# A change to a kernel

A Trainium2 kernel in raw Bass. Each change is traced through the code before it is run; then its result is given, and at the end why.

## The inputs

From the reference program:

~~~python
kernel_name = 'mk_gnn_preln_d1_gnn_r8_0f360e'
_drawn_inputs = setup_inputs
def setup_inputs(seed: int=0):
    np.random.seed(seed)
    _w = jnp.asarray
    def _rec_inputs():
        import jax
        import jax.numpy as jnp
        _gk = jax.random.key(seed)
        x = -0.0009044 + 1 * jax.random.normal(jax.random.fold_in(_gk, 1), (12500, 16), jnp.float32)
        src = jax.random.randint(jax.random.fold_in(_gk, 2), (400000,), 0, 12500, jnp.int32)
        dst = jnp.minimum((12500 * jax.random.uniform(jax.random.fold_in(_gk, 3), (400000,)) ** 2.0).astype(jnp.int32), 99999)
        _o = jnp.argsort(dst, stable=True)
        src = src[_o]
        dst = dst[_o]
        edge_attr_64 = -2.32664e-05 + 0.999985 * jax.random.normal(jax.random.fold_in(_gk, 12), (400000, 64), jnp.float32)
        edge_weight1 = jax.random.uniform(jax.random.fold_in(_gk, 13), (400000, 1), jnp.float32, 0.0, 1)
        return (x, src, dst, edge_attr_64, edge_weight1)
    x, src, dst, edge_attr_64, edge_weight1 = _rec_inputs()
    def _L0_gnn_setup():
        import jax, jax.numpy as jnp
        import numpy as np
        N_NODES = 12500
        N_EDGES = 800000
        H = 16
        RF_DIM = 64
        key = jax.random.key(seed)
        ks = jax.random.split(key, 7)
        feat = jax.random.normal(ks[0], (N_NODES, H), dtype=jnp.float32)
        review_feat = jax.random.normal(ks[1], (N_EDGES, RF_DIM), dtype=jnp.float32)
        edge_w = jax.random.uniform(ks[2], (N_EDGES, 1), dtype=jnp.float32)
        src_idx = jax.random.randint(ks[3], (N_EDGES,), 0, N_NODES, dtype=jnp.int32)
        dst_idx = jax.random.randint(ks[4], (N_EDGES,), 0, N_NODES, dtype=jnp.int32)
        b1 = float(np.sqrt(6.0 / (H + H)))
        W_node = jax.random.uniform(ks[5], (H, H), minval=-b1, maxval=b1, dtype=jnp.float32)
        b2 = float(np.sqrt(6.0 / (H + RF_DIM)))
        W_review = jax.random.uniform(ks[6], (H, RF_DIM), minval=-b2, maxval=b2, dtype=jnp.float32)
        return {'feat': feat, 'review_feat': review_feat, 'edge_w': edge_w, 'src_idx': src_idx, 'dst_idx': dst_idx, 'W_node': W_node, 'W_review': W_review}
    _L0_gnn_all = _L0_gnn_setup()
    _L0_gnn_in = {k: v for k, v in _L0_gnn_all.items() if k in ('W_node', 'W_review')}
    del _L0_gnn_all
    return {'x': x, 'src': src, 'dst': dst, 'edge_attr_64': edge_attr_64, 'edge_weight1': edge_weight1, 'L0_gnn_W_node': _L0_gnn_in['W_node'], 'L0_gnn_W_review': _L0_gnn_in['W_review']}
def setup_inputs(seed=0):
    import zlib
    import numpy as np
    out = dict(_drawn_inputs(seed))
    spreads = {}
    factors = {}
    for name, (base, spread) in spreads.items():
        noise = np.random.default_rng([zlib.crc32(name.encode()), seed]).standard_normal(out[name].shape)
        drawn = base * np.exp(spread * noise) if base else spread * noise
        out[name] = jnp.asarray(drawn.astype(out[name].dtype))
    for name, factor in factors.items():
        out[name] = (out[name] * factor).astype(out[name].dtype)
    return out
~~~

## The kernel

This version passes the check below. Parts that the changes do not touch are left out, as marked.

~~~python
from contextlib import ExitStack
import concourse.bass as bass
from concourse import mybir
ALU = mybir.AluOpType
ACT = mybir.ActivationFunctionType
AX = mybir.AxisListType
F32 = mybir.dt.float32
I32 = mybir.dt.int32
F16 = mybir.dt.float16
U8 = mybir.dt.uint8
P = 128
J = 5
GROUP = J * P
WINDOW = 64
EPS = 1e-5
BANK = 512
LISTS = 125
CHUNK = 25 * P
GATHERED = 10
SORTED = 15
GROUPS = LISTS // J
CHUNKS = 98
NA = 4
LOW = NA * P
STEPS = 16
RANKS = P // STEPS
WIDTH = (4, 6, 7, 7, 7, 8, 8, 8, 8, 8, 8, 8, 7, 7, 6, 5)
BACK = (12.0, 10.0, 12.0, 13.0, 12.0, 14.5, 15.0, 15.5, 16.25, 17.5, 17.0, 16.5, 15.0, 16.0, 14.0, 13.0)
WIDEST = 8
# ... lines 30 to 32 left out
ROUNDS_SRC = 12
# ... lines 34 to 37 left out
BLOCKS = STEPS // 2
COLS = 2 * RANKS
HOT = COLS * LISTS + 4
SCALE = 8192.0
ROUNDER = float(3 << 22)
RS = 5
RP = 8
RH = 4
SUMS = [[]] + [list(range(25 * (x - 1) // 15, 25 * x // 15)) for x in range(1, STEPS)]
# ... lines 47 to 65 left out
):
    N, H = x.shape
    E, R = edge_attr.shape
    F = R + H
    FS = R + 2 * H
    C = LISTS
    NP = N // C
    TILES = E // P
    NG = TILES // J
    NQ = GATHERED * GROUPS
    NSG = SORTED * GROUPS
    QT = GATHERED * LISTS
    NPAD = CHUNKS * P
# ... lines 79 to 81 left out
    low_dram = nc.dram_tensor("low_dram", (1, SORTED * P * LISTS + 4), F16, kind="Internal").ap()
    base_dram = nc.dram_tensor("base_dram", (2, NG), F32, kind="Internal").ap()
    BLOCK = 32
    QB = NPAD // (4 * BLOCK)
    ROUNDS = 7
    RB = QB // ROUNDS
# ... lines 88 to 98 left out
    with ExitStack() as ctx:
        def sb(name, shape, dt=F32):
            return ctx.enter_context(nc.sbuf_tensor(name, shape, dt))
        def sem(name):
            return ctx.enter_context(nc.semaphore(name))
# ... lines 104 to 106 left out
        rel_t = sb("rel_t", [P, TILES])
# ... lines 108 to 110 left out
        digit0 = sb("digit0", [C, SORTED, P], F16)
        digit_now = sb("digit_now", [C, SORTED, P], F16)
        table = sb("table", [P, 2, CHUNKS, H], F16)
        ident = sb("ident", [P, P])
        mask = sb("mask", [C, WIDEST, P], U8)
        low_all = sb("low_all", [P, 2, HOT], F16)
        big = sb("big", [P, 2 * NA * HOT // 2 + P * H])
        masked = sb("masked", [C, RANKS, FOLD, H])
# ... lines 119 to 126 stand in the diff
        beyond = big[0:C, NA * HOT:NA * HOT + SORTED * P].rearrange("p (u j) -> p u j", j=P)
        x_blocks = big[:, at:at + QB * H].rearrange("p (k f) -> p k f", f=H)
        out_sb = big[:, at + QB * H:at + 2 * QB * H].rearrange("p (k f) -> p k f", f=H)
        turned_back = big[:, NA * HOT:NA * HOT + 2 * RB * BLOCK].rearrange("p (i k f) -> p i k f", i=2, f=BLOCK)
        assert at + 2 * QB * H <= NA * HOT
        key_a = src_f[:, GATHERED * P:].rearrange("p (u j) -> p u j", j=P)
        by_rank_raw = sb("by_rank", [P, LISTS * H])
# ... lines 134 to 140 stand in the diff
        sel_s = mid[:, RS * J * FS:RS * J * (FS + WINDOW)].rearrange("p (s j w) -> p s j w", s=RS, w=WINDOW)
        hit_s = mid[:, RS * J * (FS + WINDOW):].bitcast(F16).rearrange("p (s j w) -> p s j w", s=RS, w=WINDOW)
# ... lines 143 to 148 stand in the diff
        perm_raw = sb("perm", [P, RS * P * (J + 1) // 2])
        perm = perm_raw[:].bitcast(F16).rearrange("p (s e q) -> p s e q", s=RS, q=J + 1)
        h_rows = perm_raw[:, 0:CHUNKS * H]
        iota_i = sel_p[:, 0, 0:2, :].rearrange("p j w -> p (j w)").bitcast(I32)
# ... lines 153 to 155 left out
        iota = sb("iota", [P, P])
        edge_no = sb("edge_no", [P, P, J + 1], F16)
        own_i = sb("own_i", [P, NA], I32)
        own = sb("own", [P, NA])
        digit = sb("digit", [P, WIDEST], F16)
        width_row = sb("width_row", [P, P])
        top_row = sb("top_row", [P, P])
        zeros = sb("zeros", [P, H])
        ones = sb("ones", [P, P])
# ... lines 165 to 171 stand in the diff
        turn = sb("turn", [P, 8])
        turn_i = sb("turn_i", [1, 1], I32)
        count_p = sb("count_p", [P, 1])
        count_s = sb("count_s", [P, 1])
        h_only = sb("h_only", [P, 1])
        found = [ctx.enter_context(nc.psum_tensor(f"found{i}", [P, 2 * BANK], F32)) for i in range(2)]
        seg = [ctx.enter_context(nc.psum_tensor(f"seg{i}", [P, BANK], F32)) for i in range(2)]
        edge_h = [ctx.enter_context(nc.psum_tensor(f"edge_h{i}", [P, BANK], F32)) for i in range(2)]
        HP = J * 2 * H
        turn_bank = [found[0][:, 0:BANK], found[0][:, BANK:2 * BANK], found[1][:, 0:BANK], found[1][:, BANK:2 * BANK]]
# ... lines 182 to 187 stand in the diff
        made = sem("made")
        zeros_made = sem("zeros_made")
# ... lines 190 to 195 left out
        h_stored = sem("h_stored")
        h_second = sem("h_second")
        h_back = sem("h_back")
        src_float = sem("src_float")
        rel_done = sem("rel_done")
        span_done = sem("span_done")
        span_out = sem("span_out")
        span_in = sem("span_in")
        pos_done = sem("pos_done")
        low_done = sem("low_done")
        turned = sem("turned")
        placed = sem("placed")
        low_stored = sem("low_stored")
        w_scaled = sem("w_scaled")
        w_placed = sem("w_placed")
        pass_open = sem("pass_open")
        begun_sp, begun_pool, begun_act, begun_dve, begun_pe = [sem(f"begun_{e}") for e in ("sp", "pool", "act", "dve", "pe")]
        next_step = sem("next_step")
        NEXT = 20
        top_done = sem("top_done")
        table_done = sem("table_done")
        low_in = [sem("low_in0"), sem("low_in1")]
        hot_in = sem("hot_in")
# ... lines 219 to 240 left out
        over_found = sem("over_found")
        over_all = sem("over_all")
        reach_done = sem("reach_done")
# ... lines 244 to 248 left out
        block = ctx.enter_context(nc.Block())
        PARTS = 4
# ... lines 251 to 262 stand in the diff
        def groups_unsorted(x):
            return SUMS[x + 1] if x + 1 < STEPS else []
# ... lines 265 to 274 left out
        def passes_on(eng):
            eng.wait_ge(reach_done, 1)
            return eng.value_load(reach_i[0:1, 0:1], min_val=1, max_val=ROUNDS_SRC * (N // WINDOW + 1))
# ... lines 278 to 284 stand in the diff
            sp.dma_start(w_rows[:, R:F], w_node).then_inc(w_in, 16)
            sp.dma_start(w_rows[:, F:FS], w_node).then_inc(w_in, 16)
            sp.wait_ge(zeros_made, 1)
            for i in range(2):
                sp.dma_start(h_ext[i * NPAD + N:(i + 1) * NPAD, :], zeros[0:NPAD - N, :]).then_inc(h_second, 16)
            sp.dma_start(low_dram[:, SORTED * P * LISTS:], zeros[0:1, 0:2].bitcast(F16)).then_inc(low_stored, 16)
# ... lines 291 to 300 stand in the diff
            def load_low(u, b, slot):
                nc.sync.dma_start(low_all[:, slot, :], low_dram[:, bass.ds(u * (P * LISTS) + b * (COLS * LISTS), HOT)].to_broadcast([P, HOT])
                             ).then_inc(low_in[slot], 16)
            def load_s(u, g):
                rows = edge_attr[bass.ds((u + GATHERED) * (LISTS * P) + g * GROUP, GROUP), :]
                sp.dma_start(vals_s[:, g % RS, :, 0:R], rows.rearrange("(j e) f -> e j f", j=J)).then_inc(ea_s[g % RS], 16)
            def load_p(q, slot):
                rows = edge_attr[bass.ds(q * GROUP, GROUP), :]
                sp.dma_start(vals_p[:, slot, :, 0:R], rows.rearrange("(j e) f -> e j f", j=J)).then_inc(ea_p[slot], 16)
            end = sp.alloc_register("end_sp")
            sp.reg_mov(end, 1 << 20)
            with sp.Fori(0, end) as ps:
                sp.wait_ge(pass_open, ps + 1)
                sp.sem_inc(begun_sp, 1)
                roll = sp.value_load(turn_i[0:1, 0:1], min_val=0, max_val=ROUNDS_SRC - 1)
                sp.dma_start(h_rows.rearrange("p (k f) -> p k f", f=H),
# ... lines 317 to 332 stand in the diff
                    load_p(q + RP, x % RP)
                def sums_s(u, g):
                    sp.wait_ge(summed_s, ps * NSG + u * GROUPS + g + 1)
                    sp.sem_inc(begun_sp, 1)
# ... lines 337 to 353 left out
                for dram, place in by_blocks(x, x_blocks, 0, QB):
                    sp.dma_start(place, dram).then_inc(x_again, 16)
# ... lines 356 to 360 left out
                            sums_s(SORTED - 1, g)
                sp.wait_ge(reach_done, ps + 1)
# ... lines 363 to 372 stand in the diff
                sp.wait_ge(out_done, high_round)
                for dram, place in by_blocks(out, out_sb, low_round * RB, high_round * RB):
                    sp.dma_start(dram, place).then_inc(out_stored, 16)
# ... lines 376 to 378 left out
        def _(pool):
# ... lines 380 to 382 left out
            nc.gpsimd.affine_select(out=h_only[:], in_=h_only[:], compare_op=ALU.is_ge, fill=0.0, base=-R,
                                    pattern=[[0, 1]], channel_multiplier=1)
# ... lines 385 to 391 stand in the diff
                nc.gpsimd.memset(back_row[:, x * RANKS:(x + 1) * RANKS], float(BACK[x]))
            nc.gpsimd.memset(turn[:], 0.0)
# ... lines 394 to 396 left out
            nc.gpsimd.memset(turn_i[:], 0)
            nc.gpsimd.memset(w_cols[:], 0.0)
# ... lines 399 to 410 stand in the diff
                        pool.sem_inc(begun_pool, 1)
                    for j in range(J):
# ... lines 413 to 416 left out
                pool.wait_ge(reach_done, ps + 1)
                pool.sem_inc(begun_pool, 1)
                pool.reg_load(end, reach_i[0:1, 0:1])
# ... lines 420 to 428 stand in the diff
            act.wait_ge(made, 1)
# ... lines 430 to 438 stand in the diff
            act.wait_ge(turned, FIRST_W + 1)
            nc.scalar.copy(w_cols[:, 0:H], turn_bank[FIRST_W % 4][0:FS, 0:H]).then_inc(placed, 1)
            for i, (k, m) in enumerate(rank_parts):
                n = FIRST_POS + i
                act.wait_ge(turned, n + 1)
                nc.scalar.copy(pos_t[:, k:k + m, :, 0:J],
# ... lines 445 to 460 stand in the diff
            act.reg_mov(end, 1 << 20)
            with act.Fori(0, end) as ps:
                def weigh(sel, hit, tile):
                    for j in range(J):
                        last = nc.scalar.activation(sel[:, j, :], hit[:, j, :], ACT.Copy, scale=wgt_t[:, bass.ds(tile + j, 1)])
# ... lines 466 to 469 left out
                def sel_of_s(u, g):
                    act.wait_ge(hit_s_in, ps * NSG + u * GROUPS + g + 1)
                    weigh(sel_s[:, g % RS], hit_s[:, g % RS], u * LISTS + (QT + g * J)).then_inc(sel_s_in, 1)
                def place_h(u, g):
                    act.wait_ge(unsorted, ps * NSG + u * GROUPS + SUMS[step_of(g)][-1] + 1)
                    nc.scalar.copy(vals_s[:, g % RS, :, R:FS],
                                   edge_of(g).rearrange("p (q f) -> p q f", f=2 * H)).then_inc(h_placed, 1)
                def round_ranks(u):
                    for i in range(2):
                        act.wait_ge(ranks_turned, ps * (2 * SORTED) + u * 2 + i + 1)
# ... lines 480 to 487 stand in the diff
                    sel_of_p(step + 2, step + 2)
                    if step + 2 >= STEPS:
# ... lines 490 to 492 left out
                with act.Fori(0, SORTED - 1) as t:
                    for step in range(STEPS):
                        for g in SUMS[step]:
                            place_h(t, g)
                        sel_of_p((t + 1) * STEPS + (step + 2), step + 2)
                        for g in groups_ahead(step):
# ... lines 499 to 505 stand in the diff
                    if step + 2 < STEPS:
                        for g in groups_ahead(step):
                            sel_of_s(SORTED - 1, g)
                act.wait_ge(reach_done, ps + 1)
                act.sem_inc(begun_act, 1)
                act.reg_load(end, reach_i[0:1, 0:1])
        @block.vector
        def _(dve):
            steps = [0]
            def link(ins):
                steps[0] += 1
                ins.then_inc(chain, 1)
                dve.wait_ge(chain, steps[0])
            dve.sem_inc(pass_open, 1)
            dve.wait_ge(x_in, 16)
            link(nc.vector.tensor_reduce(stat[:, 0, :], x_sb, AX.X, ALU.add))
            link(nc.vector.tensor_scalar(stat[:, 1, :], stat[:, 0, :], 1.0 / H, None, ALU.mult))
            link(nc.vector.tensor_tensor(xc, x_sb, stat[:, 1, :].unsqueeze(2).to_broadcast([C, NP, H]), ALU.subtract))
# ... lines 524 to 550 stand in the diff
                away = width // 2
                while away:
# ... lines 553 to 559 left out
                    link(nc.vector.tensor_tensor(new_hi, old[:, :, 0:away], old_hi, ALU.max))
                    here, there = there, here
# ... lines 562 to 567 stand in the diff
            link(nc.vector.tensor_scalar(start_row, start_row, ROUNDER, None, ALU.add))
            link(nc.vector.tensor_scalar(start_row, start_row, ROUNDER, None, ALU.subtract))
# ... lines 570 to 575 stand in the diff
            link(nc.vector.tensor_scalar(reach[:, 1:2], reach[:, 0:1], 1.0 / WINDOW, 0.5 / WINDOW - 0.5, ALU.mult, ALU.add))
# ... lines 577 to 607 stand in the diff
                def make_hot(u, x):
                    b = x // 2 + 1
                    if x % 2 == 0:
                        ahead = ps * (SORTED * BLOCKS // 2 * 16) + u * (BLOCKS // 2 * 16) + (b // 2 * 16 + 16)
                        dve.wait_ge(low_in[b % 2], ahead)
                        hot_column(b % 2, 0)
                        hot_column(b % 2, 1)
                    else:
                        hot_column(b % 2, 2)
                        hot_column(b % 2, 3).then_inc(hot_in, 1)
# ... lines 618 to 653 left out
                def make_perm(u, g):
                    nc.vector.tensor_tensor(perm[:, g % RS], edge_no[:],
                                            pos_t[:, bass.ds(u, 1), g, :].to_broadcast([P, P, J + 1]),
                                            ALU.is_equal).then_inc(perm_in, 1)
                def add_p(q, x, before):
                    base = dve.value_load(base_row[0:1, bass.ds(q, 1)], min_val=0, max_val=N)
# ... lines 660 to 664 left out
                def add_s(u, g, before):
                    base = dve.value_load(base_row[0:1, bass.ds(u * GROUPS + (NQ + g), 1)], min_val=0, max_val=N)
# ... lines 667 to 669 left out
                    nc.vector.scalar_tensor_tensor(out=window, in0=seg_s(g),
                                                   scalar=count_s[0:FS, 0:1], in1=window, op0=ALU.mult, op1=ALU.add).then_inc(acc_step, 1)
                def split_ranks(u):
                    for i in range(2):
                        dve.wait_ge(ranks_turned, ps * (2 * SORTED) + u * 2 + i + 1)
                        dve.wait_ge(rank_top, ps * (2 * SORTED) + u * 2 + i + 1)
                        fs = slice(i * HALF_F, (i + 1) * HALF_F)
# ... lines 677 to 685 stand in the diff
                mark(0)
                for step in range(STEPS):
# ... lines 688 to 750 left out
                def after(ins):
                    nxt[0] += 1
                    ins.then_inc(next_step, 1)
# ... lines 754 to 759 stand in the diff
                            dve.sem_inc(begun_dve, 1)
                        if step - 1 < REST:
# ... lines 762 to 798 stand in the diff
                        after(nc.vector.tensor_scalar(rel_t[:], rel_t[:], turn[:, 3:4], None, ALU.subtract))
                dve.wait_ge(acc_step, ps * NG + NG + 1)
# ... lines 801 to 805 left out
                dve.sem_inc(pass_open, 1)
                dve.wait_ge(reach_done, ps + 1)
# ... lines 808 to 820 left out
        def _(pe):
            pe.wait_ge(ident_done, 1)
            turns = [0]
            def turn_blocks(tiles):
                n = turns[0]
                turns[0] += 1
                if n >= 4:
                    pe.wait_ge(placed, n - 3)
# ... lines 829 to 840 stand in the diff
            pe.wait_ge(w_scaled, 1)
            pe.wait_ge(placed, FIRST_W - 3)
            nc.tensor.transpose(turn_bank[FIRST_W % 4][0:FS, 0:H], w_rows[:], ident[0:H, 0:H]).then_inc(turned, 1)
            turns[0] += 1
            pe.wait_ge(pos_done, 1)
            for k, m in rank_parts:
                turn_blocks([key_b[:, k + q, :] for q in range(m)])
# ... lines 848 to 853 stand in the diff
            with pe.Fori(0, end) as ps:
                def look_up(u, x):
                    if x % 2 == 0:
                        pe.wait_ge(hot_in, ps * (SORTED * BLOCKS) + u * BLOCKS + (x // 2 + 1))
# ... lines 858 to 862 left out
                    for r in range(RANKS):
# ... lines 864 to 866 left out
                        for a in range(NA):
                            for part in range(2):
                                rows = table[:, part, first + a:first + a + NA * (WIDTH[x] - 1) + 1:NA, :]
                                last = nc.tensor.matmul(found[x % 2][:, r * P:r * P + n], hot[:, x // 2 % 2, a, col:col + P], rows,
                                                        start=(a == 0 and part == 0), stop=(a == NA - 1 and part == 1), skip_group_check=True)
                    last.then_inc(found_in, 1)
                def turn_ranks(u):
                    for i in range(2):
                        pe.wait_ge(chosen, ps * (SORTED * STEPS) + u * STEPS + STEPS)
                        for f in range(HALF_F):
                            last = nc.tensor.transpose(found[i][:, f * P:f * P + C], found_h[:, :, i * HALF_F + f], ident[0:C, 0:C])
# ... lines 878 to 973 left out
~~~

## The check

Each version is built for the chip and then run in the instruction-level simulator with its race detector on. The run must end, and the outputs must be finite and agree with the reference within bounds. A version can fail by a data race, a semaphore race, a deadlock, NaN or inf, wrong values, a read of memory that it has not written, or a refusal by the build. The simulator fills memory that was never written with NaN and refuses most reads of bytes that still belong to an earlier tile.

## Change 1, to the kernel above

~~~diff
--- before.py
+++ after.py
@@ -119,8 +119,8 @@
         hot = big[:, 0:NA * HOT].bitcast(F16).rearrange("p (k a n) -> p k a n", k=2, a=NA)
         found_h = big[0:C, NA * HOT:NA * HOT + P * H].rearrange("p (j f) -> p j f", f=H)
         src_f = big[0:C, 0:CHUNK]
-        dst_f = big[0:C, CHUNK:2 * CHUNK]
-        wgt_f = big[0:C, 2 * CHUNK:3 * CHUNK]
+        wgt_f = big[0:C, CHUNK:2 * CHUNK]
+        dst_f = big[0:C, 2 * CHUNK:3 * CHUNK]
         src_i = src_f.bitcast(I32)
         dst_i = dst_f.bitcast(I32)
         at = NA * HOT // 2
@@ -134,7 +134,6 @@
         by_rank = by_rank_raw[:].bitcast(F16).rearrange("p (i f l) -> p i f l", i=2, f=H)
         key_b = by_rank_raw[0:C, 0:SORTED * P].rearrange("p (u j) -> p u j", j=P)
         node = wgt_f[:, 0:SORTED * P].rearrange("p (u j) -> p u j", j=P)
-        temp = dst_f[:, 0:SORTED * P].rearrange("p (u j) -> p u j", j=P)
         low_sb = by_rank_raw[:, 0:SORTED * LISTS // 2 + 1].bitcast(F16)[:, 0:SORTED * LISTS].rearrange("p (u l) -> p u l", l=LISTS)
         mid = sb("mid", [P, RS * J * (FS + WINDOW + WINDOW // 2)])
         vals_s = mid[:, 0:RS * J * FS].rearrange("p (s j f) -> p s j f", s=RS, f=FS)
@@ -143,6 +142,8 @@
         x_sb = mid[0:C, 0:NP * H].rearrange("p (i f) -> p i f", f=H)
         xc = mid[0:C, NP * H:2 * NP * H].rearrange("p (i f) -> p i f", f=H)
         sq = mid[0:C, 2 * NP * H:3 * NP * H].rearrange("p (i f) -> p i f", f=H)
+        temp = mid[0:C, 0:SORTED * P].rearrange("p (u j) -> p u j", j=P)
+        span_row = mid[0:1, RS * J * FS:RS * J * FS + 2 * NG].rearrange("p (k g) -> p k g", k=2)
         vals_p = sb("vals_p", [P, RP, J, F])
         sel_p = sb("sel_p", [P, RH, J, WINDOW])
         hit_p = sb("hit_p", [P, RH, J, WINDOW], F16)
@@ -165,7 +166,6 @@
         w_rows = sb("w_rows", [H, FS])
         w_cols = sb("w_cols", [FS, BLOCK])
         span = sb("span", [C, 3, J])
-        span_row = low_all[0:1].rearrange("p k n -> p (k n)").bitcast(F32)[:, 0:2 * NG].rearrange("p (k g) -> p k g", k=2)
         reach = sb("reach", [1, 4])
         reach_i = sb("reach_i", [1, 1], I32)
         over = sb("over", [P, 2])
@@ -182,6 +182,9 @@
         result = turn_bank + [edge_h[0][:], edge_h[1][:], seg[0][:]]
         x_in = sem("x_in")
         src_in = sem("src_in")
+        rest_in = sem("rest_in")
+        rows_made = sem("rows_made")
+        digits_made = sem("digits_made")
         dst_in = sem("dst_in")
         wgt_in = sem("wgt_in")
         w_in = sem("w_in")
@@ -251,12 +254,12 @@
         idx_parts = [(k, min(PARTS, GATHERED - k)) for k in range(0, GATHERED, PARTS)]
         tile_parts = [(k, min(PARTS, 25 - k)) for k in range(0, 25, PARTS)]
         rank_parts = [(k, min(PARTS, SORTED - k)) for k in range(0, SORTED, PARTS)]
-        FIRST_REL = len(idx_parts)
-        FIRST_WGT = FIRST_REL + len(tile_parts)
+        FIRST_WGT = len(idx_parts)
         FIRST_W = FIRST_WGT + len(tile_parts)
         FIRST_POS = FIRST_W + 1
         FIRST_LOW = FIRST_POS + len(rank_parts)
-        TURNS = FIRST_LOW + len(rank_parts)
+        FIRST_REL = FIRST_LOW + len(rank_parts)
+        TURNS = FIRST_REL + len(tile_parts)
         HALF_F = H // 2
         def groups_ahead(x):
             return SUMS[x + 2] if x + 2 < STEPS else SUMS[x + 2 - STEPS]
@@ -278,7 +281,10 @@
         @block.sync
         def _(sp):
             sp.dma_start(x_sb, x.rearrange("(p i) f -> p i f", p=C)).then_inc(x_in, 16)
-            sp.dma_start(src_i.rearrange("p (u e) -> p u e", e=P), src.rearrange("(u p e) -> p u e", p=C, e=P)).then_inc(src_in, 16)
+            src_tiles = src.rearrange("(u p e) -> p u e", p=C, e=P)
+            src_place = src_i.rearrange("p (u e) -> p u e", e=P)
+            sp.dma_start(src_place[:, GATHERED:, :], src_tiles[:, GATHERED:, :]).then_inc(src_in, 16)
+            sp.dma_start(src_place[:, 0:GATHERED, :], src_tiles[:, 0:GATHERED, :]).then_inc(rest_in, 16)
             sp.dma_start(dst_i, dst.rearrange("(c e) -> c e", c=C)).then_inc(dst_in, 16)
             sp.dma_start(wgt_f, edge_weight.rearrange("(c e) o -> c (e o)", c=C)).then_inc(wgt_in, 16)
             sp.dma_start(w_rows[:, 0:R], w_review).then_inc(w_in, 16)
@@ -291,10 +297,6 @@
             sp.wait_ge(h_done, 1)
             sp.dma_start(h_ext[0:N, :].rearrange("(p i) f -> p i f", p=C), xc).then_inc(h_stored, 16)
             sp.dma_start(h_ext[NPAD:NPAD + N, :].rearrange("(p i) f -> p i f", p=C), xc).then_inc(h_second, 16)
-            sp.wait_ge(span_done, 1)
-            sp.dma_start(base_dram.rearrange("k (c s) -> c k s", c=C), span[:, 0:2, :]).then_inc(span_out, 16)
-            sp.wait_ge(span_out, 16)
-            sp.dma_start(span_row, base_dram.rearrange("(o k) g -> o k g", o=1)).then_inc(span_in, 16)
             sp.wait_ge(h_stored, 16)
             sp.wait_ge(h_second, 3 * 16)
             sp.wait_ge(made, 1)
@@ -317,16 +319,17 @@
                              h_ext[bass.ds(roll * (SHIFT * P), NPAD), :].rearrange("(k p) f -> p k f", p=P)).then_inc(h_back, 16)
                 for q in range(RP):
                     load_p(q, q)
+                sp.wait_ge(digits_made, 2)
                 for g in range(RS):
                     load_s(0, g)
                 def low_ahead(u, x, next_u):
                     b = x // 2
-                    sp.wait_ge(hot_in, ps * (SORTED * BLOCKS) + u * BLOCKS + b + 2)
+                    sp.wait_ge(hot_in, ps * (SORTED * BLOCKS) + u * BLOCKS + b + 1)
                     sp.sem_inc(begun_sp, 1)
-                    if b + 3 < BLOCKS:
-                        load_low(u, b + 3, (b + 1) % 2)
+                    if b + 2 < BLOCKS:
+                        load_low(u, b + 2, b % 2)
                     else:
-                        load_low(next_u, b + 3 - BLOCKS, (b + 1) % 2)
+                        load_low(next_u, b + 2 - BLOCKS, b % 2)
                 def sums_p(q, x):
                     sp.wait_ge(summed_p, ps * NQ + q + 1)
                     sp.sem_inc(begun_sp, 1)
@@ -363,10 +366,10 @@
                 sp.sem_inc(begun_sp, 1)
                 sp.reg_load(end, reach_i[0:1, 0:1])
             loops = passes_on(sp)
-            ahead = [sp.snap(loops * (SORTED * BLOCKS // 2 * 16) + n) for n in (32, 16)]
-            sp.wait_ge(low_in[0], ahead[0])
+            ahead = sp.snap(loops * (SORTED * BLOCKS // 2 * 16) + 16)
+            sp.wait_ge(low_in[0], ahead)
             sp.sem_inc(begun_sp, 1)
-            sp.wait_ge(low_in[1], ahead[1])
+            sp.wait_ge(low_in[1], ahead)
             sp.sem_inc(begun_sp, 1)
             stored = 0
             for low_round, high_round in ((0, 3), (3, 6), (6, ROUNDS)):
@@ -385,7 +388,7 @@
             nc.gpsimd.affine_select(out=ident[:], in_=ident[:], compare_op=ALU.not_equal, fill=1.0, base=0,
                                     pattern=[[-1, P]], channel_multiplier=1).then_inc(ident_done, 1)
             nc.gpsimd.memset(zeros[:], 0.0).then_inc(zeros_made, 1)
-            nc.gpsimd.iota(iota_i, pattern=[[1, P]], base=0, channel_multiplier=0)
+            nc.gpsimd.iota(iota_i, pattern=[[1, P]], base=0, channel_multiplier=0).then_inc(rows_made, 1)
             nc.gpsimd.iota(own_i[:], pattern=[[P, NA]], base=0, channel_multiplier=1)
             for x in range(STEPS):
                 nc.gpsimd.memset(width_row[:, x * RANKS:(x + 1) * RANKS], float(WIDTH[x]))
@@ -399,12 +402,18 @@
             nc.gpsimd.memset(pos_t[:], 0.0).then_inc(made, 1)
             nc.gpsimd.memset(acc, 0.0).then_inc(acc_step, 1)
             pool.wait_ge(h_stored, 16)
-            pool.wait_ge(placed, FIRST_REL)
+            pool.wait_ge(placed, FIRST_WGT)
             end = pool.alloc_register("end_pool")
             pool.reg_mov(end, 1 << 20)
             with pool.Fori(0, end) as ps:
                 pool.wait_ge(pass_open, ps + 1)
+                pool.wait_ge(h_back, ps * 16 + 16)
                 pool.sem_inc(begun_pool, 1)
+                nc.gpsimd.tensor_copy(table[:, 0].rearrange("p k f -> p (k f)"), h_rows).then_inc(top_done, 1)
+                pool.wait_ge(top_done, ps + 1)
+                pool.sem_inc(begun_pool, 1)
+                nc.gpsimd.tensor_tensor(table[:, 1].rearrange("p k f -> p (k f)"), h_rows,
+                                        table[:, 0].rearrange("p k f -> p (k f)"), ALU.subtract).then_inc(table_done, 1)
                 for q in range(NQ):
                     if q >= RP:
                         pool.wait_ge(summed_p, ps * NQ + (q - RP + 1))
@@ -420,9 +429,11 @@
         @block.scalar
         def _(act):
             act.wait_ge(src_in, 16)
-            nc.scalar.copy(src_f, src_i).then_inc(src_float, 1)
+            nc.scalar.copy(src_f[:, GATHERED * P:], src_i[:, GATHERED * P:]).then_inc(src_float, 1)
             act.wait_ge(var_done, 1)
             nc.scalar.activation(stat[:, 2, :], stat[:, 1, :], ACT.Sqrt, scale=1.0 / (SCALE * SCALE)).then_inc(std_done, 1)
+            act.wait_ge(rest_in, 16)
+            nc.scalar.copy(src_f[:, 0:GATHERED * P], src_i[:, 0:GATHERED * P]).then_inc(src_float, 1)
             def place(n, dest, blocks):
                 act.wait_ge(turned, n + 1)
                 nc.scalar.copy(dest, turn_bank[n % 4][:, 0:blocks * C].rearrange("p (k c) -> p k c", c=C)).then_inc(placed, 1)
@@ -430,9 +441,6 @@
             by_list = idx_t[:].rearrange("p (k c) -> p k c", c=C)
             for i, (k, m) in enumerate(idx_parts):
                 place(i, by_list[:, k:k + m, :], m)
-            rel_by_chunk = rel_t[:].rearrange("p (c k) -> p k c", c=C)
-            for i, (k, m) in enumerate(tile_parts):
-                place(FIRST_REL + i, rel_by_chunk[:, k:k + m, :], m)
             wgt_by_chunk = wgt_t[:].rearrange("p (c k) -> p k c", c=C)
             for i, (k, m) in enumerate(tile_parts):
                 place(FIRST_WGT + i, wgt_by_chunk[:, k:k + m, :], m)
@@ -445,16 +453,20 @@
                                turn_bank[n % 4][:, 0:m * C].rearrange("p (k g q) -> p k g q", g=GROUPS, q=J)).then_inc(placed, 1)
             for i, (k, m) in enumerate(rank_parts):
                 place(FIRST_LOW + i, low_sb[:, k:k + m, :], m)
-            act.wait_ge(placed, TURNS)
+            act.wait_ge(placed, FIRST_REL)
             nc.scalar.dma_start(low_dram[0:1, 0:SORTED * P * LISTS].rearrange("o (u j l) -> (o j) u l", u=SORTED, l=LISTS), low_sb
                                 ).then_inc(low_stored, 16)
+            act.wait_ge(span_done, 1)
+            nc.scalar.dma_start(base_dram.rearrange("k (c s) -> c k s", c=C), span[:, 0:2, :]).then_inc(span_out, 16)
             act.wait_ge(low_stored, 32)
             for b in range(2):
                 nc.scalar.dma_start(low_all[:, b, :], low_dram[:, b * COLS * LISTS:b * COLS * LISTS + HOT].to_broadcast([P, HOT])
                                     ).then_inc(low_in[b], 16)
-            act.wait_ge(hot_in, 1)
-            nc.scalar.dma_start(low_all[:, 0, :], low_dram[:, 2 * COLS * LISTS:2 * COLS * LISTS + HOT].to_broadcast([P, HOT])
-                                ).then_inc(low_in[0], 16)
+            act.wait_ge(span_out, 16)
+            nc.scalar.dma_start(span_row, base_dram.rearrange("(o k) g -> o k g", o=1)).then_inc(span_in, 16)
+            rel_by_chunk = rel_t[:].rearrange("p (c k) -> p k c", c=C)
+            for i, (k, m) in enumerate(tile_parts):
+                place(FIRST_REL + i, rel_by_chunk[:, k:k + m, :], m)
             act.wait_ge(h_stored, 16)
             act.wait_ge(h_second, 3 * 16)
             end = act.alloc_register("end_act")
@@ -480,8 +492,6 @@
                         nc.scalar.copy(by_rank[:, 0, i * HALF_F:(i + 1) * HALF_F, :],
                                        found[i][:].rearrange("p (f l) -> p f l", l=P)[:, :, 0:C]).then_inc(rank_top, 1)
                 act.wait_ge(pass_open, ps + 1)
-                act.wait_ge(h_back, ps * 16 + 16)
-                nc.scalar.copy(table[:, 0].rearrange("p k f -> p (k f)"), h_rows).then_inc(top_done, 1)
                 sel_of_p(0, 0)
                 sel_of_p(1, 1)
                 for step in range(STEPS):
@@ -499,7 +509,7 @@
                             sel_of_s(t if step + 2 < STEPS else t + 1, g)
                     round_ranks(t + 1)
                 for step in range(STEPS):
-                    for g in SUMS[step]:
+                    for g in groups_unsorted(step):
                         place_h(SORTED - 1, g)
                     if SORTED * STEPS + step + 2 < NQ:
                         sel_of_p(SORTED * STEPS + step + 2, step + 2)
@@ -524,27 +534,17 @@
             link(nc.vector.tensor_tensor(sq, xc, xc, ALU.mult))
             link(nc.vector.tensor_reduce(stat[:, 0, :], sq, AX.X, ALU.add))
             nc.vector.tensor_scalar(stat[:, 1, :], stat[:, 0, :], 1.0 / H, EPS, ALU.mult, ALU.add).then_inc(var_done, 1)
+            dve.wait_ge(rows_made, 1)
+            dve.wait_ge(src_float, 1)
+            link(nc.vector.tensor_copy(iota[:], iota_i))
+            link(nc.vector.scalar_tensor_tensor(out=key_a, in0=key_a, scalar=float(P),
+                                                in1=iota[0:C, :].unsqueeze(1).to_broadcast([C, SORTED, P]),
+                                                op0=ALU.mult, op1=ALU.add))
             dve.wait_ge(std_done, 1)
             link(nc.vector.reciprocal(stat[:, 3, :], stat[:, 2, :]))
             nc.vector.scalar_tensor_tensor(out=xc, in0=xc, scalar=0.0,
                                            in1=stat[:, 3, :].unsqueeze(2).to_broadcast([C, NP, H]),
                                            op0=ALU.max, op1=ALU.mult).then_inc(h_done, 1)
-            dve.wait_ge(dst_in, 16)
-            link(nc.vector.tensor_scalar(dst_f, dst_i, float(N), None, ALU.min))
-            by_group = dst_f.rearrange("c (s e) -> c s e", s=J)
-            link(nc.vector.tensor_reduce(span[:, 0, :], by_group, AX.X, ALU.min))
-            link(nc.vector.tensor_reduce(span[:, 2, :], by_group, AX.X, ALU.max))
-            nc.vector.tensor_tensor(span[:, 1, :], span[:, 2, :], span[:, 0, :], ALU.subtract).then_inc(span_done, 1)
-            nc.vector.tensor_tensor(by_group, by_group, span[:, 0, :].unsqueeze(2).to_broadcast([C, J, GROUP]),
-                                    ALU.subtract).then_inc(rel_done, 1)
-            dve.wait_ge(w_in, 48)
-            nc.vector.tensor_scalar(w_rows[:, R:FS], w_rows[:, R:FS], 1.0 / SCALE, None, ALU.mult).then_inc(w_scaled, 1)
-            dve.wait_ge(made, 1)
-            dve.wait_ge(src_float, 1)
-            link(nc.vector.tensor_copy(iota[:], iota_i))
-            link(nc.vector.scalar_tensor_tensor(out=key_a, in0=key_a, scalar=float(P),
-                                                in1=iota[0:C, :].unsqueeze(1).to_broadcast([C, SORTED, P]),
-                                                op0=ALU.mult, op1=ALU.add))
             here, there = key_a, key_b
             width = 2
             while width <= P:
@@ -562,6 +562,9 @@
                     away //= 2
                 width *= 2
             assert here is key_a
+            dve.wait_ge(w_in, 48)
+            nc.vector.tensor_scalar(w_rows[:, R:FS], w_rows[:, R:FS], 1.0 / SCALE, None, ALU.mult).then_inc(w_scaled, 1)
+            dve.wait_ge(made, 1)
             link(nc.vector.tensor_scalar(start_row, iota[:], 98.0 / 128.0, 49.0 / 128.0, ALU.mult, ALU.add))
             link(nc.vector.tensor_tensor(start_row, start_row, back_row, ALU.subtract))
             link(nc.vector.tensor_scalar(start_row, start_row, 0.0, 1.0 / 256.0 - 0.5, ALU.max, ALU.add))
@@ -570,6 +573,42 @@
             link(nc.vector.tensor_scalar(top_row[:], width_row[:], float(-NA), float(CHUNKS), ALU.mult, ALU.add))
             link(nc.vector.tensor_tensor(start_row, start_row, top_row[:], ALU.min))
             link(nc.vector.tensor_scalar(start_row, start_row, float(P), None, ALU.mult))
+            dve.wait_ge(turned, FIRST_W)
+            link(nc.vector.tensor_scalar(node, key_a, 1.0 / P, 0.5 / P - 0.5, ALU.mult, ALU.add))
+            link(nc.vector.tensor_scalar(node, node, ROUNDER, None, ALU.add))
+            link(nc.vector.tensor_scalar(node, node, ROUNDER, None, ALU.subtract))
+            nc.vector.scalar_tensor_tensor(out=key_b, in0=node, scalar=float(-P), in1=key_a, op0=ALU.mult, op1=ALU.add).then_inc(pos_done, 1)
+            dve.wait_ge(pos_done, 1)
+            dve.wait_ge(h_stored, 16)
+            dve.wait_ge(h_second, 3 * 16)
+            link(nc.vector.tensor_tensor(node, node, start_row[0:C, :].unsqueeze(1).to_broadcast([C, SORTED, P]), ALU.subtract))
+            link(nc.vector.tensor_scalar(temp, node, 0.0, float(NPAD), ALU.is_lt, ALU.mult))
+            link(nc.vector.tensor_tensor(node, node, temp, ALU.add))
+            link(nc.vector.tensor_scalar(temp, node, 1.0 / LOW, 0.5 / LOW - 0.5, ALU.mult, ALU.add))
+            link(nc.vector.tensor_scalar(temp, temp, ROUNDER, None, ALU.add))
+            link(nc.vector.tensor_scalar(temp, temp, ROUNDER, None, ALU.subtract))
+            nc.vector.scalar_tensor_tensor(out=key_a, in0=temp, scalar=float(-LOW), in1=node, op0=ALU.mult, op1=ALU.add).then_inc(low_done, 1)
+            nc.vector.tensor_copy(digit0[:], temp).then_inc(digits_made, 1)
+            nc.vector.tensor_copy(digit_now[:], temp).then_inc(digits_made, 1)
+            nc.vector.tensor_copy(own[:], own_i[:])
+            nc.vector.tensor_copy(digit[:], iota[:, 0:WIDEST])
+            link(nc.vector.tensor_copy(edge_no[:], iota[:].unsqueeze(2).to_broadcast([P, P, J + 1])))
+            dve.wait_ge(dst_in, 16)
+            link(nc.vector.tensor_scalar(dst_f, dst_i, float(N), None, ALU.min))
+            by_group = dst_f.rearrange("c (s e) -> c s e", s=J)
+            link(nc.vector.tensor_reduce(span[:, 0, :], by_group, AX.X, ALU.min))
+            link(nc.vector.tensor_reduce(span[:, 2, :], by_group, AX.X, ALU.max))
+            nc.vector.tensor_tensor(span[:, 1, :], span[:, 2, :], span[:, 0, :], ALU.subtract).then_inc(span_done, 1)
+            nc.vector.tensor_tensor(by_group, by_group, span[:, 0, :].unsqueeze(2).to_broadcast([C, J, GROUP]),
+                                    ALU.subtract).then_inc(rel_done, 1)
+            def hot_column(k, a):
+                return nc.vector.tensor_scalar(hot[:, k, a, :], low_all[:, k, :], own[:, a:a + 1], None, ALU.is_equal)
+            dve.wait_ge(digits_made, 2)
+            dve.wait_ge(placed, FIRST_REL)
+            dve.wait_ge(low_in[0], 16)
+            for a in range(NA):
+                last = hot_column(0, a)
+            last.then_inc(hot_in, 1)
             dve.wait_ge(span_in, 16)
             nc.vector.tensor_copy(base_row, span_row[:, 0, :])
             link(nc.vector.tensor_reduce(reach[:, 0:1], span_row[:, 1, :], AX.X, ALU.max))
@@ -577,31 +616,7 @@
             link(nc.vector.tensor_scalar(reach[:, 1:2], reach[:, 1:2], ROUNDER, None, ALU.add))
             link(nc.vector.tensor_scalar(reach[:, 1:2], reach[:, 1:2], ROUNDER, None, ALU.subtract))
             link(nc.vector.tensor_scalar(reach[:, 1:2], reach[:, 1:2], 1.0, None, ALU.add))
-            dve.wait_ge(turned, FIRST_W)
-            link(nc.vector.tensor_scalar(node, key_a, 1.0 / P, 0.5 / P - 0.5, ALU.mult, ALU.add))
-            link(nc.vector.tensor_scalar(node, node, ROUNDER, None, ALU.add))
-            link(nc.vector.tensor_scalar(node, node, ROUNDER, None, ALU.subtract))
-            nc.vector.scalar_tensor_tensor(out=key_b, in0=node, scalar=float(-P), in1=key_a, op0=ALU.mult, op1=ALU.add).then_inc(pos_done, 1)
-            dve.wait_ge(pos_done, 1)
-            link(nc.vector.tensor_tensor(node, node, start_row[0:C, :].unsqueeze(1).to_broadcast([C, SORTED, P]), ALU.subtract))
-            link(nc.vector.tensor_scalar(temp, node, 0.0, float(NPAD), ALU.is_lt, ALU.mult))
-            link(nc.vector.tensor_tensor(node, node, temp, ALU.add))
-            link(nc.vector.tensor_scalar(temp, node, 1.0 / LOW, 0.5 / LOW - 0.5, ALU.mult, ALU.add))
-            link(nc.vector.tensor_scalar(temp, temp, ROUNDER, None, ALU.add))
-            link(nc.vector.tensor_scalar(temp, temp, ROUNDER, None, ALU.subtract))
-            nc.vector.scalar_tensor_tensor(out=key_a, in0=temp, scalar=float(-LOW), in1=node, op0=ALU.mult, op1=ALU.add).then_inc(low_done, 1)
-            nc.vector.tensor_copy(digit0[:], temp)
-            link(nc.vector.tensor_copy(digit_now[:], temp))
-            nc.vector.tensor_copy(own[:], own_i[:])
-            nc.vector.tensor_copy(digit[:], iota[:, 0:WIDEST])
-            link(nc.vector.tensor_copy(edge_no[:], iota[:].unsqueeze(2).to_broadcast([P, P, J + 1])))
             dve.wait_ge(placed, TURNS)
-            def hot_column(k, a):
-                return nc.vector.tensor_scalar(hot[:, k, a, :], low_all[:, k, :], own[:, a:a + 1], None, ALU.is_equal)
-            dve.wait_ge(low_in[0], 16)
-            for a in range(NA):
-                last = hot_column(0, a)
-            last.then_inc(hot_in, 1)
             end = dve.alloc_register("end_dve")
             dve.reg_mov(end, 1 << 20)
             with dve.Fori(0, end) as ps:
@@ -677,9 +692,6 @@
                         nc.vector.tensor_tensor(by_rank[:, 1, fs, :],
                                                 found[i][:].rearrange("p (f l) -> p f l", l=P)[:, :, 0:C],
                                                 by_rank[:, 0, fs, :], ALU.subtract).then_inc(rank_in, 1)
-                dve.wait_ge(top_done, ps + 1)
-                nc.vector.tensor_tensor(table[:, 1].rearrange("p k f -> p (k f)"), h_rows,
-                                        table[:, 0].rearrange("p k f -> p (k f)"), ALU.subtract).then_inc(table_done, 1)
                 added = ps * NG + 1
                 hits_p(0, 0)
                 hits_p(1, 1)
@@ -754,6 +766,38 @@
                     dve.wait_ge(next_step, ps * NEXT + nxt[0])
                     dve.sem_inc(begun_dve, 1)
                 for step in range(STEPS + 1):
+                    if step + 1 < STEPS:
+                        for g in groups_unsorted(step + 1):
+                            make_perm(u, g)
+                    if step == 0:
+                        nc.vector.tensor_tensor(beyond, digit0[:], width_row[0:C, :].unsqueeze(1).to_broadcast([C, SORTED, P]), ALU.is_ge
+                                                ).then_inc(next_step, 1)
+                    if step == 1:
+                        dve.wait_ge(next_step, ps * NEXT + 1)
+                        nc.vector.tensor_reduce(over[0:C, 0:1], beyond.rearrange("p u j -> p (u j)"), AX.X, ALU.max).then_inc(over_found, 1)
+                    if step == 4:
+                        dve.wait_ge(over_all, ps + 1)
+                        after(nc.vector.tensor_scalar(turn[:, 1:2], found[0][:, 0:1], 1.0, float(ROUNDS_SRC - 1), ALU.min, ALU.mult))
+                        after(nc.vector.tensor_scalar(turn[:, 1:2], turn[:, 1:2], 1.0, None, ALU.add))
+                        after(nc.vector.tensor_tensor(reach[:, 2:3], reach[:, 1:2], turn[0:1, 1:2], ALU.mult))
+                        nc.vector.tensor_copy(reach_i[:], reach[:, 2:3]).then_inc(reach_done, 1)
+                    if step == 5:
+                        after(nc.vector.tensor_scalar(turn[:, 0:1], turn[:, 0:1], 1.0, None, ALU.add))
+                        after(nc.vector.tensor_tensor(turn[:, 2:3], turn[:, 0:1], turn[:, 1:2], ALU.is_lt))
+                        after(nc.vector.tensor_tensor(turn[:, 0:1], turn[:, 0:1], turn[:, 2:3], ALU.mult))
+                        after(nc.vector.tensor_scalar(turn[:, 3:4], turn[:, 2:3], float(-WINDOW), float(WINDOW), ALU.mult, ALU.add))
+                    if step == 6:
+                        after(nc.vector.tensor_copy(turn_i[:], turn[0:1, 0:1]))
+                        after(nc.vector.tensor_scalar(turn[:, 6:7], turn[:, 0:1], 0.0, None, ALU.is_equal))
+                        after(nc.vector.tensor_scalar(turn[:, 4:5], turn[:, 0:1], -2.0, None, ALU.mult))
+                        after(nc.vector.tensor_scalar(turn[:, 5:6], turn[:, 6:7], -2000.0, -2.0, ALU.mult, ALU.add))
+                    if step == 7:
+                        after(nc.vector.tensor_scalar(top_row[:], width_row[:], turn[:, 5:6], None, ALU.add))
+                        after(nc.vector.tensor_scalar(digit_now[:], digit0[:], turn[0:C, 4:5], None, ALU.add))
+                    if step == 8:
+                        after(nc.vector.tensor_tensor(beyond, digit_now[:], top_row[0:C, :].unsqueeze(1).to_broadcast([C, SORTED, P]), ALU.is_lt))
+                    if step == 9:
+                        after(nc.vector.scalar_tensor_tensor(out=digit_now[:], in0=beyond, scalar=100.0, in1=digit_now[:], op0=ALU.mult, op1=ALU.add))
                     if step:
                         if SUMS[step - 1]:
                             dve.wait_ge(summed_s, ps * NSG + u * GROUPS + SUMS[step - 1][-1] + 1)
@@ -762,37 +806,11 @@
                             add_p(SORTED * STEPS + step - 1, step - 1, added + place_p(step - 1, True))
                         for g in SUMS[step - 1]:
                             add_s(u, g, added + place_s(g, True))
-                    if step + 1 < STEPS:
-                        for g in groups_unsorted(step + 1):
-                            make_perm(u, g)
                     if step + 2 < REST:
                         hits_p(SORTED * STEPS + step + 2, step + 2)
                     if step + 2 < STEPS:
                         for g in groups_ahead(step):
                             hits_s(u, g)
-                    if step == 0:
-                        nc.vector.tensor_tensor(beyond, digit0[:], width_row[0:C, :].unsqueeze(1).to_broadcast([C, SORTED, P]), ALU.is_ge
-                                                ).then_inc(next_step, 1)
-                        dve.wait_ge(next_step, ps * NEXT + 1)
-                        nc.vector.tensor_reduce(over[0:C, 0:1], beyond.rearrange("p u j -> p (u j)"), AX.X, ALU.max).then_inc(over_found, 1)
-                    if step == 4:
-                        dve.wait_ge(over_all, ps + 1)
-                        after(nc.vector.tensor_scalar(turn[:, 1:2], found[0][:, 0:1], 1.0, float(ROUNDS_SRC - 1), ALU.min, ALU.mult))
-                        after(nc.vector.tensor_scalar(turn[:, 1:2], turn[:, 1:2], 1.0, None, ALU.add))
-                        after(nc.vector.tensor_tensor(reach[:, 2:3], reach[:, 1:2], turn[0:1, 1:2], ALU.mult))
-                        nc.vector.tensor_copy(reach_i[:], reach[:, 2:3]).then_inc(reach_done, 1)
-                        after(nc.vector.tensor_scalar(turn[:, 0:1], turn[:, 0:1], 1.0, None, ALU.add))
-                        after(nc.vector.tensor_tensor(turn[:, 2:3], turn[:, 0:1], turn[:, 1:2], ALU.is_lt))
-                        after(nc.vector.tensor_tensor(turn[:, 0:1], turn[:, 0:1], turn[:, 2:3], ALU.mult))
-                        after(nc.vector.tensor_scalar(turn[:, 3:4], turn[:, 2:3], float(-WINDOW), float(WINDOW), ALU.mult, ALU.add))
-                        after(nc.vector.tensor_copy(turn_i[:], turn[0:1, 0:1]))
-                        after(nc.vector.tensor_scalar(turn[:, 6:7], turn[:, 0:1], 0.0, None, ALU.is_equal))
-                        after(nc.vector.tensor_scalar(turn[:, 4:5], turn[:, 0:1], -2.0, None, ALU.mult))
-                        after(nc.vector.tensor_scalar(turn[:, 5:6], turn[:, 6:7], -2000.0, -2.0, ALU.mult, ALU.add))
-                        after(nc.vector.tensor_scalar(top_row[:], width_row[:], turn[:, 5:6], None, ALU.add))
-                        after(nc.vector.tensor_scalar(digit_now[:], digit0[:], turn[0:C, 4:5], None, ALU.add))
-                        after(nc.vector.tensor_tensor(beyond, digit_now[:], top_row[0:C, :].unsqueeze(1).to_broadcast([C, SORTED, P]), ALU.is_lt))
-                        after(nc.vector.scalar_tensor_tensor(out=digit_now[:], in0=beyond, scalar=100.0, in1=digit_now[:], op0=ALU.mult, op1=ALU.add))
                     if step == STEPS - 2:
                         dve.wait_ge(hit_s_in, ps * NSG + NSG)
                         dve.wait_ge(hit_p_in, ps * NQ + NQ)
@@ -829,12 +847,9 @@
                 for q, tile in enumerate(tiles):
                     last = nc.tensor.transpose(turn_bank[n % 4][:, q * C:(q + 1) * C], tile, ident[0:C, 0:C])
                 last.then_inc(turned, 1)
-            pe.wait_ge(src_float, 1)
+            pe.wait_ge(src_float, 2)
             for k, m in idx_parts:
                 turn_blocks([src_f[:, (k + q) * P:(k + q + 1) * P] for q in range(m)])
-            pe.wait_ge(rel_done, 1)
-            for k, m in tile_parts:
-                turn_blocks([dst_f[:, (k + q) * P:(k + q + 1) * P] for q in range(m)])
             pe.wait_ge(wgt_in, 16)
             for k, m in tile_parts:
                 turn_blocks([wgt_f[:, (k + q) * P:(k + q + 1) * P] for q in range(m)])
@@ -848,6 +863,9 @@
             pe.wait_ge(low_done, 1)
             for k, m in rank_parts:
                 turn_blocks([key_a[:, k + q, :] for q in range(m)])
+            pe.wait_ge(rel_done, 1)
+            for k, m in tile_parts:
+                turn_blocks([dst_f[:, (k + q) * P:(k + q + 1) * P] for q in range(m)])
             pe.wait_ge(placed, TURNS)
             end = pe.alloc_register("end_pe")
             pe.reg_mov(end, 1 << 20)
~~~

### Trace

1. Hunks in order.
 - `dst_f`/`wgt_f` swap places in `big`.
 - `temp` and `span_row` move into `mid`.
 - Semaphores `rest_in`, `rows_made`, `digits_made` are added.
 - `FIRST_REL` moves last.
 - The `src` load splits in two. The span DMAs leave SP for ACT.
 - SP gains `digits_made`. `low_ahead` runs two blocks ahead, not three, and the final `low_in` waits become 16.
 - Pool builds `table` (was ACT and DVE).
 - ACT: split copy, `rel` placed last, one fewer preload, `place_h` over `groups_unsorted(step)` in the last phase.
 - DVE: the sort runs earlier, span work later, the first hot block before `placed, TURNS`; in the last phase `make_perm` goes first and the turn bookkeeping is spread over steps.
 - PE: `rel` transposes last.

2. Layout of `big`. `HOT` = 16*125+4 = 2004, so `hot` covers floats 0..8016, slot 0 being 0..4008. `key_a` is 1280..3200, `wgt_f` 3200..6400, `node` 3200..5120, `dst_f` 6400..9600; `big` has 10064. Does the early `hot_column(0, a)` overwrite anything PE still reads? PE may then be transposing `dst_f`, which lies above 4008. The `key_a` and `wgt_f` transposes are covered by `dve.wait_ge(placed, FIRST_REL)`. Slot 1 is written only in the loop, after `placed, TURNS`. Disjoint.

3. Turn numbers: `idx_parts` 3, `tile_parts` 7, `rank_parts` 4. `FIRST_WGT`=3, `FIRST_W`=10, `FIRST_POS`=11, `FIRST_LOW`=15, `FIRST_REL`=19, `TURNS`=26. PE issues idx 0-2, wgt 3-9, W 10, pos 11-14, low 15-18, rel 19-25; ACT places in that order. W uses bank 2 after `placed` >= 7, when turn 6 has left that bank. `node` is written after `turned` >= 10, so wgt has been read.

4. `mid`: `FS`=96, so `vals_s` is 0..2400, `sel_s` 2400..4000, `hit_s` 4000..4800. `x_sb` is 0..1600, `xc` 1600..3200. `temp` is 0..1920, over the head of `xc`. Is the store of `xc` finished? DVE waits `h_stored` 16 and `h_second` 48 (two zero DMAs and the store) before the first `temp` write. The full counts mean the DMAs landed, as the Trainium skill's page on DMA states. SP's `load_s` overwrites `temp` only after `digits_made` 2, raised by the two copies that read it last; the read by the `low_done` instruction precedes them in DVE's FIFO.

5. `span_row` is floats 2400..3650 of partition 0, over `xc`, `sq` and later `sel_s`. ACT issues its DMA after `placed` 19, which follows `low_done`, which follows DVE's `h_stored` and `h_second` waits. DVE reads it after `span_in` 16. `sel_s` is written by ACT only after `hit_s_in` from the loop, later on DVE. `base_dram` is read after `span_out` 16. Ordered.

6. Preamble cycles. ACT raises `src_float` 1 before it waits `var_done`; DVE raises `var_done` before it waits `src_float` 1. The sort touches columns 1280 up, while the second copy and PE's idx transposes touch 0..1280. `iota_i` is ready by `rows_made`. `own_i` is read after `made`. Lines 553-559 of the sort are left out; the printed operands are only key views. ACT's wait on `span_done` precedes the low loads; DVE raises `span_done` and `rel_done` before it waits for `low_in` or `span_in`. No cycle.

7. Low blocks. Preloads: block 0 in slot 0, block 1 in slot 1, each semaphore 16. `hot_in` is 1 before the loop. `low_ahead` for b=0 waits `hot_in` >= 1 and loads block 2 into slot 0, giving 32; `make_hot(0, 2)` has b=2 and asks `2//2*16+16` = 32. For b=1 it waits 2 and fills slot 1 to 32, asked at b=3: 32. For b=6 it loads next block 0, and x=14 has b=8, asking u*64+80, which is that DMA. Each load follows the previous consumption of its slot, so one DMA per semaphore is in flight. Per pass 60 loads per slot = 960, with 16 over: the final `loops*960 + 16` is exact for both.

8. `table` on Pool. Operands are SBUF fp32 and fp16, no PSUM. The second op reads `table[:, 0]` and waits `top_done`, as the Trainium skill's GPSIMD page requires between dependent Pool instructions. Its semaphores count one per pass. `h_rows` aliases `perm_raw[:, 0:1568]`, and DVE no longer orders `make_perm` behind its own table read. Can `make_perm` overwrite it? PE's look-ups need `table`, and the first `make_perm` needs `pos_t` of a processed list plus the look-up steps of the prologue, which wait for PE's results. PE's wait on `table_done` is in left-out lines; the diff keeps that semaphore and its count per pass.

9. ACT's last phase. It now places `SUMS[step+1]` at `step`; steps 0..15 cover `SUMS[1]`..`SUMS[15]` once. Is the slot `g % 5` free? Three steps hold five groups, so the previous owner belongs to `SUMS[step-2]`. `place_h` waits for `unsorted` of its group, and PE is in order with that older sum earlier, if PE unsorts one step ahead as the name `groups_unsorted` suggests. PE's lines are left out.

10. `make_perm` now runs before the `summed_s` wait. At step k it writes `SUMS[k+2]` over the slots of `SUMS[k-1]`, while DVE has waited only for sums of step k-2. Race with PE's read of `perm`? PE reads `perm` when unsorting, which for `SUMS[k-1]` is PE step k-2. The sums of step k-2 cover it if unsorting precedes summing inside a PE step. At k=2, `SUMS[0]` is empty, but step 1 has an `add_p` of step 0 under `step - 1 < REST` (`REST` being 10 by 250-240), which would give the same order. The PE order is left out, so this remains the weakest point; no printed line contradicts it.

11. Turn bookkeeping. `next_step` increments: 1, 3, 4, 4, 2, 1, 1 = 16 before the `rel_t` part, the same as before and in the same sequence; step 1 waits `ps * NEXT + 1` for the step 0 write. `over_found` comes at step 1 before the first summed wait there, so PE waiting for it even at its step 0 could not lock. `turn_i` is written at step 6, well before `pass_open` releases SP's `value_load`. `top_row` and `digit_now` are final by step 9.

12. Weighing: the preamble and counters close in full. The riskiest access is `make_perm` over a `perm` slot read by PE, closed by the preceding step's `summed_s`/`summed_p` wait given unsort-before-sum on PE. No certain fault was found; a data race there is the second choice. Forecast: it passes.

Verdict before the run: it passes the check (chance of passing: 74 in 100).

### Result

The version passed the check. It also gave the right result on a Trainium2 chip.

## Why change 1 passed

A near version failed with a data race:

~~~text
RaceCondition: Single-core race (core 0)
WRITE(mid) without proper synchronization with prior op WRITE(mid) that updates ea_s4 to 16, but this WRITE only waited on ea_s4 >= 0. Both are SDMA packets (numbered per (queue, engine) ring, over the whole run, in the order their producers registered them): prior is packets on HWDGE queue of SP (qSPDynamicHW) engines 0,1,2,3,4,5,6,7,8,9,10,11,12,13,14,15 (#26 on engine 0); current is packets on HWDGE queue of Activation (qActDynamicHW) engines 0 (#4 on engine 0): different DMA queues, and nothing but a waited semaphore orders packets across queues. Remedy: wait the earlier DMA's semaphore be [cut]
[cut]
~~~

From that version to this one:

~~~diff
--- before.py
+++ after.py
@@ -144,5 +144,5 @@
         sq = mid[0:C, 2 * NP * H:3 * NP * H].rearrange("p (i f) -> p i f", f=H)
         temp = mid[0:C, 0:SORTED * P].rearrange("p (u j) -> p u j", j=P)
-        span_row = mid[0:1, SORTED * P:SORTED * P + 2 * NG].rearrange("p (k g) -> p k g", k=2)
+        span_row = mid[0:1, RS * J * FS:RS * J * FS + 2 * NG].rearrange("p (k g) -> p k g", k=2)
         vals_p = sb("vals_p", [P, RP, J, F])
         sel_p = sb("sel_p", [P, RH, J, WINDOW])
~~~

The tight place is `span_row` inside `mid`. `load_s` writes the first 64 of each tile's 96 floats in `vals_s`, floats 0 to 2400, which is five slots of 480. SP issues those loads after `digits_made` 2; ACT issues the `span_row` DMA after `span_out` 16. No wait orders the two DMAs, so only their addresses can keep them apart.

`span_row = mid[0:1, RS * J * FS:...]` starts at 5*5*96 = 2400 and ends at 3650, past every slot. The near version started at `SORTED * P` = 1920 and ended at 3170, so it covered all of slot 4 (1920 to 2400) in partition 0. Its message fits: the prior write "updates ea_s4 to 16", which is `load_s(0, 4)` on SP's queue. The current write, on Activation's queue and engine 0 alone, must be the `span_row` load, although the message does not name it: no other printed DMA on that queue writes `mid`, and the one line that differs moves only `span_row`.

The deciding rule stands in the message and on the DMA page: nothing but a waited semaphore orders packets across queues. In the kernel before the change `span_row` lay in `low_all`, away from `vals_s`.

The other users of 2400 to 3650 are ordered. The store of `xc` has ended by DVE's `h_stored` and `h_second` waits, which precede `low_done` and so `placed` 19. `sel_s` waits for `hit_s_in`, raised in the loop after `span_row` is read.

The trace in hindsight. The forecast was right. Step 5 gave the deciding range, 2400 to 3650, and step 4 gave `vals_s` as 0 to 2400. Neither asked whether SP's `load_s` could meet ACT's `span_row` DMA, the near version's race.

Step 8 is false twice. "needs `pos_t` of a processed list": `pos_t` is filled in the preamble, before any pass. "requires between dependent Pool instructions": the GPSIMD page asks it when a different core wrote the partitions; both `table` instructions cover the same ones.

Steps 8, 9 and 10 rested on left-out PE lines, 10 on a guess that unsorting precedes summing. The pass shows no race found there in the simulator, nor a wrong result in the chip run.

To carry over. When a small buffer is moved into a shared one and its DMA goes to another queue, compare its range with every slot the other queue's loads fill; where they overlap, only a waited semaphore orders the writes.
